# A change to a kernel

A Trainium2 kernel in raw Bass. Each change is traced through the code before it is run; then its result is given, and at the end why.

## The inputs

The reference program's inputs, by name, type and shape:

~~~text
x: float32 [16, 512, 128]
adj: float32 [512, 512]
L0_gnn_alpha_train: float32 [512]
L0_gnn_w: float32 [128, 128]
L0_gnn_d: float32 [128]
L0_gnn_fc_in_w: float32 [128, 128]
L0_gnn_fc_in_b: float32 [128]
L0_ffn_router_w: float32 [8, 128]
L0_ffn_w1: float32 [8, 128, 128]
L0_ffn_b1: float32 [8, 128]
L0_ffn_w2: float32 [8, 128, 128]
L0_ffn_b2: float32 [8, 128]
~~~

## The kernel

This version passes the check below. Parts that the changes do not touch are left out, as marked.

~~~python
import concourse.bass as bass
from concourse import mybir
from contextlib import ExitStack
from math import comb as binomial
FP32 = mybir.dt.float32
F32R = mybir.dt.float32r
I32 = mybir.dt.int32
ALU = mybir.AluOpType
ACT = mybir.ActivationFunctionType
AX = mybir.AxisListType
P = 128
STEPS = 8
DT = 1.0 / STEPS
EPS = 1e-5
BABY = 3
LAG = 4
LOW_DVE = (0, 3, 4, 8, 15)
RING = 5
def build(nc, x, adj, alpha, w, d, fc_w, fc_b, router_w, w1, b1, w2, b2, comb_rows, out):
    B, N, D = x.shape
    E = router_w.shape[0]
    NT = N // P
    GB = 2
    GROUPS = B // GB
    T = NT * GB
    ITEMS = GB * E
    W = GB * D
    C = 2 * E
    V = 5 * E
    K = STEPS + 1
    assert D == P and K == BABY * BABY and N == 512
    ctx = ExitStack()
    with ctx:
        def sb(name, shape, dt=FP32):
            return ctx.enter_context(nc.sbuf_tensor(name, shape, dt))
        def sem(name):
            return ctx.enter_context(nc.semaphore(name))
        ident = sb("ident", [P, P])
        ident_dt = sb("ident_dt", [P, P])
        alpha_rows = sb("alpha_rows", [NT, P])
        rows = sb("rows", [E + 2 + E, P])
        cols = sb("cols", [P, NT + E + 2 + E])
        A_COL, B1_COL, D_COL, FB_COL, RT_COL = 0, NT, NT + E, NT + E + 1, NT + E + 2
        node = sb("node", [P, 6, NT])
        ones = sb("ones", [P, P], F32R)
        dclip = sb("dclip", [P, 1])
        w_raw = sb("w_raw", [P, 2, P])
        wT = sb("wT", [P, 2, P])
        LT = sb("LT", [P, BABY, 2, NT, N], F32R)
        M = sb("M", [P, 2, BABY, BABY, D], F32R)
        bias = sb("bias", [P, NT, BABY, D])
        w1s = sb("w1s", [P, 2, E, D], F32R)
        w2s = sb("w2s", [P, 2, E, D], F32R)
        b2s = sb("b2s", [GB * V, GB, D], F32R)
        rts = sb("rts", [P, C], F32R)
        rank_i = sb("rank_i", [P, T, E], I32)
        rank = sb("rank", [P, T, E])
        nhalf = sb("nhalf", [P, T])
        xn = sb("xn", [P, NT, GB, D])
        xg = sb("xg", [P, NT, GB, D])
        x0 = sb("x0", [P, NT, GB, D])
        x0s = sb("x0s", [P, 2, NT, GB, D], F32R)
        GT = sb("GT", [P, GB, BABY, 2, N], F32R)
        y1s = GT[:, 1].rearrange("p i s n -> p (i s n)")[:, 0:2 * T * D] \
            .rearrange("p (s t b c) -> p s t b c", s=2, t=NT, b=GB)
        Q = sb("Q", [P, BABY, NT, GB, D])
        y1 = Q[:, 2]
        x1 = Q[:, 0]
        w12_raw = Q[:, 0:2].rearrange("p k t b c -> p k (t b) c")
        Rp = Q[:, 2].rearrange("p t b c -> p (t b) c")
        scr = sb("scr", [P, 2, K, D])
        SK = scr[:, 0]
        crep = scr[:, 1]
        z = scr[:, 0, 0:T, :].rearrange("p (t b) c -> p t b c", b=GB)
        res = scr[:, 1, 0:T, :].rearrange("p (t b) c -> p t b c", b=GB)
        bn = sb("bn", [P, 2, T, 6])
        mv = sb("mv", [P, 2, 3, T])
        ve = sb("ve", [P, 2, T])
        rstd = sb("rstd", [P, 2, T])
        zT = sb("zT", [P, 2, GB, N], F32R)
        zT_next = sb("zT_next", [P, 2, N], F32R)
        rt = sb("rt", [P, 6, T, E])
        rm = sb("rm", [P, 10, T])
        cc = sb("cc", [P, T, 5, E])
        combT = sb("combT", [GB * V, N], F32R)
        comb_out = sb("comb_out", [GB * V, N])
        work = sb("work", [P, 5, N])
        hid = work[:, 0:2]
        scaled = work[:, 2:5]
        Lnat = work[:, 0:4]
        scs = sb("scs", [P, RING, 2, N], F32R)
        Lns = scs[:, 0:NT, :, :].rearrange("p r s n -> p s r n")
        y2s = scs[:, 0:NT].rearrange("p r s n -> p (r s n)")[:, 0:2 * T * D] \
            .rearrange("p (s t b c) -> p s t b c", s=2, t=NT, b=GB)
        yT = sb("yT", [P, N])
        outs = sb("outs", [P, GB, NT, D])
        b2_raw = yT[0:GB * V, :].rearrange("p (s b c) -> p s b c", s=2, c=D)
        b2_high = outs[0:GB * V, 0, 0:GB, :]
        v2_diag = outs[:, 1]
        def rep(i):
            if i % E < 6:
                return GT[:, i // E].rearrange("p i s n -> p (i s) n")[:, i % E, :].bitcast(FP32)
            return Q[:, 1 + i // E].rearrange("p t b c -> p (t b c)").rearrange("p (r n) -> p r n", n=N)[:, i % E - 6, :]
        bank = [ctx.enter_context(nc.psum_tensor(f"bank{i}", [P, 512], FP32)) for i in range(8)]
        rows_in, alpha_in, w_in, fc_in, w12_in, b2_in = (
            sem(n) for n in ("rows_in", "alpha_in", "w_in", "fc_in", "w12_in", "b2_in"))
        adj_in = [sem(f"adj_in{t}") for t in range(NT)]
        adj_scaled = sem("adj_scaled")
        pool_const, pool_own = sem("pool_const"), sem("pool_own")
        rows_t, w_t, cols_ready, sig_exp = sem("rows_t"), sem("w_t"), sem("cols_ready"), sem("sig_exp")
        node_ready = sem("node_ready")
        set_own = sem("set_own")
        lnat_ready, lnat_hi, lnat_lo = sem("lnat_ready"), sem("lnat_hi"), sem("lnat_lo")
        wt_ready, weff_mm = sem("wt_ready"), sem("weff_mm")
        pow_mm, pow_ready = sem("pow_mm"), sem("pow_ready")
        lt_mm, lt_hi, lt_lo = sem("lt_mm"), sem("lt_hi"), sem("lt_lo")
        fr_mm, crep_mm, crep_ready = sem("fr_mm"), sem("crep_mm"), sem("crep_ready")
        m_sum, m_hi, m_lo = sem("m_sum"), sem("m_hi"), sem("m_lo")
        ones_ready, v2_mm, v2_read = sem("ones_ready"), sem("v2_mm"), sem("v2_read")
        wsp_hi, wsp_lo = sem("wsp_hi"), sem("wsp_lo")
        small_ready, b2_zero = sem("small_ready"), sem("b2_zero")
        x_in = [sem(f"x_in{b}") for b in range(GB)]
        xg_copied = sem("xg_copied")
        ln_own = [sem("ln1_own"), sem("ln2_own")]
        ln_ve = [sem("ln1_ve"), sem("ln2_ve")]
        ln_rstd = [sem("ln1_rstd"), sem("ln2_rstd")]
        x0_ready = sem("x0_ready")
        x0_hi, x0_lo = sem("x0_hi"), sem("x0_lo")
        x0t_mm, x0t_hi, x0t_lo = sem("x0t_mm"), sem("x0t_hi"), sem("x0t_lo")
        gt_mm, gt_hi, gt_lo = sem("gt_mm"), sem("gt_hi"), sem("gt_lo")
        q_mm, q_ready = sem("q_mm"), sem("q_ready")
        y2_hi, y2_lo = sem("y2_hi"), sem("y2_lo")
        y1_mm, y1_add = sem("y1_mm"), sem("y1_add")
        y1_hi, y1_lo = sem("y1_hi"), sem("y1_lo")
        xq_ready = sem("xq_ready")
        h8_mm, x1_add = sem("h8_mm"), sem("x1_add")
        z_ready, res_ready = sem("z_ready"), sem("res_ready")
        zt_mm, zt_hi, zt_lo = sem("zt_mm"), sem("zt_hi"), sem("zt_lo")
        zt_moved = sem("zt_moved")
        lg_mm, rt_own, rt_pre, rt_exp, comb_ready = (sem(n) for n in ("lg_mm", "rt_own", "rt_pre", "rt_exp", "comb_ready"))
        ct_mm, ct_copied, ct_high = sem("ct_mm"), sem("ct_copied"), sem("ct_high")
        comb_stored = sem("comb_stored")
        rep_in = [sem(f"rep_in{k}") for k in range(5)]
        up_mm, gelu_done, sc_ready = sem("up_mm"), sem("gelu_done"), sem("sc_ready")
        sc_hi, down_mm = sem("sc_hi"), sem("down_mm")
        sc_lo_pool, sc_lo_dve = sem("sc_lo_pool"), sem("sc_lo_dve")
        yt_copied, ot_mm = sem("yt_copied"), sem("ot_mm")
        out_add = sem("out_add")
        out_stored = sem("out_stored")
        LN_OWN = T + 2
        RT_OWN = 23
        GT_BANK = [2, 3, 0, 1]
        Y1_BANK = [2, 3, 0, 1]
        H8_BANK = [4, 5, 6, 7]
        REP_ITEMS = [0, 2, 6, 8, 14]
        Z_ITEM = 11
        UP_BANK, SUM_BANK = [4, 5, 6], [0, 1]
        X0_BANK, X0_SETUP = [0, 5], [6, 7]
        CREP_BANK, FR_BANK, V2_BANK = [1, 2, 3], [2, 0, 7], 2
        ZT_BANK, OT_BANK, LG_BANK, CT_BANK = [7, 3], [2, 6], 7, 7
        x_v = x.rearrange("(g b) (t p) c -> g b p t c", b=GB, p=P)
        out_v = out.rearrange("(g b) (t p) c -> g b p t c", b=GB, p=P)
        def of_group(v, g, b):
            return v[bass.ds(g, 1), b, :, :, :].rearrange("o p t c -> p (o t) c")
        def q_tile(i):
            return (i // 2) % GB, 2 * (i // 4) + i % 2
        def zt_part(s, b):
            return zT_next[:, s, :] if b == GB - 1 else zT[:, s, b, :]
        def wait_low(engine, h, i):
            by_dve = sum(k <= i for k in LOW_DVE)
            if i in LOW_DVE:
                engine.wait_ge(sc_lo_dve, len(LOW_DVE) * h + by_dve)
            else:
                engine.wait_ge(sc_lo_pool, (ITEMS - len(LOW_DVE)) * h + i + 1 - by_dve)
        block = ctx.enter_context(nc.Block())
        @block.sync
        def _(sp):
# ... lines 178 to 180 left out
            def load_x(g):
                for b in range(GB):
                    sp.dma_start(xn[:, :, b, :], of_group(x_v, g, b)).then_inc(x_in[b], 16)
            def next_x(g):
                sp.wait_ge(x0_ready, g)
                sp.wait_ge(xg_copied, g)
                load_x(g)
            def store(h):
                for b in range(GB):
                    sp.wait_ge(out_add, 1 + GB * h + b + 1)
                    sp.dma_start(of_group(out_v, h, b), outs[:, b, :, :]).then_inc(out_stored, 16)
            load_x(0)
            for t in range(NT):
                sp.dma_start(Lnat[:, t, :], adj[t * P:(t + 1) * P, :]).then_inc(adj_in[t], 16)
            sp.dma_start(w_raw[:, 0, :], w).then_inc(w_in, 16)
            for k, src in ((D_COL, d), (FB_COL, fc_b)):
                sp.dma_start(rows[k - NT:k - NT + 1, :], src.rearrange("(o p) -> o p", o=1)).then_inc(rows_in, 16)
            for k, src in ((B1_COL, b1), (RT_COL, router_w)):
                sp.dma_start(rows[k - NT:k - NT + E, :], src).then_inc(rows_in, 16)
            sp.dma_start(w_raw[:, 1, :], fc_w).then_inc(fc_in, 16)
            sp.dma_start(w12_raw[:, 0], w1.rearrange("e c f -> c e f")).then_inc(w12_in, 16)
            sp.dma_start(w12_raw[:, 1], w2.rearrange("e f c -> f e c")).then_inc(w12_in, 16)
# ... lines 203 to 207 left out
            def replicate(h, k, count, b, e):
                first = rep(b * E + e)
                dst = bass.AP(first.tensor, first.offset, [list(first.ap[0]), [N, count], [1, N]])
                src = comb_rows[bass.ds(h, 1), b, e:e + count, :].rearrange("o e n -> (o e) n").partition_broadcast(P)
                sp.dma_start(dst, src).then_inc(rep_in[k], 16)
            def expert_weights(h, g=None):
                sp.wait_ge(ct_copied, h + 1)
                for b in range(GB):
                    sp.dma_start(comb_rows[bass.ds(h, 1), b, :, :].rearrange("o e n -> (o e) n"),
                                 comb_out[b * V + 4 * E:(b + 1) * V, :]).then_inc(comb_stored, 16)
                if g is not None:
                    sp.wait_ge(q_ready, T * g + T)
                else:
                    sp.wait_ge(sc_ready, ITEMS * h)
                sp.wait_ge(comb_stored, 32 * h + 32)
                replicate(h, 0, 2, 0, 0)
                replicate(h, 1, 4, 0, 2)
                if g is not None:
                    sp.wait_ge(y1_add, NT * g + NT)
                replicate(h, 2, 2, 0, 6)
                if g is not None:
                    sp.wait_ge(h8_mm, NT * g + NT)
                replicate(h, 3, 6, 1, 0)
# ... lines 231 to 244 left out
        def _(pool):
            nc.gpsimd.memset(ident[:, :], 0.0).then_inc(pool_own, 1)
            pool.wait_ge(pool_own, 1)
            nc.gpsimd.affine_select(out=ident[:, :], in_=ident[:, :], compare_op=ALU.not_equal, fill=1.0,
                                    base=0, pattern=[[-1, P]], channel_multiplier=1).then_inc(pool_const, 1)
            nc.gpsimd.iota(rank_i[:, :, :], pattern=[[0, T], [-1, E]], base=E, channel_multiplier=0)
# ... lines 251 to 254 left out
            def inverse_root(n, g):
                pool.wait_ge(ln_ve[n], g + 1)
                nc.gpsimd.tensor_tensor(rstd[:, n, :], ve[:, n, :], nhalf[:, :], ALU.pow).then_inc(ln_rstd[n], 1)
            def low_x0(g):
                for b in range(GB):
                    pool.wait_ge(x0_hi, GB * g + b + 1)
                    nc.gpsimd.tensor_tensor(x0s[:, 1, :, b], x0[:, :, b], x0s[:, 0, :, b].bitcast(FP32),
                                            ALU.subtract).then_inc(x0_lo, 1)
            def item_low(h, i):
                pool.wait_ge(sc_hi, ITEMS * h + i + 1)
                nc.gpsimd.tensor_tensor(scs[:, i % RING, 1, :], scaled[:, i % 3, :],
                                        scs[:, i % RING, 0, :].bitcast(FP32), ALU.subtract).then_inc(sc_lo_pool, 1)
            def residual(h):
                pool.wait_ge(z_ready, h + 1)
                pool.wait_ge(out_add, 1 + GB * h)
                nc.gpsimd.tensor_tensor(res, x1, z, ALU.add).then_inc(res_ready, 1)
# ... lines 271 to 277 left out
            def iteration(g, first=False, final=False):
# ... lines 279 to 287 left out
                if first:
                    inverse_root(1, g)
                else:
                    for i in range(ITEMS):
                        if i not in LOW_DVE:
                            item_low(g - 1, i)
# ... lines 294 to 299 left out
            residual(GROUPS - 1)
            for i in range(ITEMS):
                if i not in LOW_DVE:
                    item_low(GROUPS - 1, i)
        @block.scalar
        def _(act):
            def high(dst, src):
                return nc.scalar.activation(dst, src, ACT.Copy)
            act.wait_ge(cols_ready, 1)
            nc.scalar.activation(node[:, 0, :], cols[:, A_COL:A_COL + NT], ACT.Exp, scale=-1.0).then_inc(sig_exp, 1)
            def high_x0(g):
                act.wait_ge(x0_ready, g + 1)
                for b in range(GB):
                    high(x0s[:, 0, :, b], x0[:, :, b]).then_inc(x0_hi, 1)
            def copy_x(g):
                act.wait_ge(x0_ready, g + 1)
                if not (isinstance(g, int) and g == 0):
                    act.wait_ge(xq_ready, g)
                high(xg[:, :, :, :], xn[:, :, :, :]).then_inc(xg_copied, 1)
            def high_x0t(g, banks=X0_BANK):
                for b in range(GB):
                    act.wait_ge(x0t_mm, GB * g + b + 1)
                    high(GT[:, b, 0, 0, :], bank[banks[b]][:, :]).then_inc(x0t_hi, 1)
            def high_gt(g, k, turn):
                act.wait_ge(gt_mm, 2 * GB * g + turn + 1)
                high(GT[:, k // 2, 1 + k % 2, 0, :], bank[GT_BANK[k]][:, :]).then_inc(gt_hi, 1)
            def high_lt(k, tiles=range(NT)):
                for a in tiles:
                    act.wait_ge(lt_mm, NT * k + a + 1)
                    high(LT[:, k, 0, a, :], bank[4 + a][:, :]).then_inc(lt_hi, 1)
# ... lines 330 to 349 left out
            act.wait_ge(m_sum, BABY)
            high(M[:, 0], SK.rearrange("p (j i) c -> p j i c", i=BABY)).then_inc(m_hi, 1)
            high_lt(2)
            def copy_sum(h, b):
                act.wait_ge(down_mm, ITEMS * h + E * (b + 1))
                if b:
                    act.wait_ge(ot_mm, GB * h + b)
                high(yT[:, :], bank[SUM_BANK[b]][:, :]).then_inc(yt_copied, 1)
            def high_z(g, b):
                act.wait_ge(zt_mm, GB * g + b + 1)
                high(zt_part(0, b), bank[ZT_BANK[b]][:, :]).then_inc(zt_hi, 1)
            def route_exp(h):
                act.wait_ge(rt_pre, h + 1)
                nc.scalar.activation(rt[:, 1], rt[:, 0], ACT.Exp).then_inc(rt_exp, 1)
            def move_zt(h):
                act.wait_ge(zt_lo, GB * h + GB)
                high(zT[:, :, GB - 1, :], zT_next[:, :, :]).then_inc(zt_moved, 1)
            def copy_comb(h):
                act.wait_ge(ct_mm, h + 1)
                if not (isinstance(h, int) and h == 0):
                    act.wait_ge(comb_stored, 32 * h)
                high(comb_out[:, :], bank[CT_BANK][0:GB * V, :]).then_inc(ct_copied, 1)
                high(combT[:, :], bank[CT_BANK][0:GB * V, :]).then_inc(ct_high, 1)
            def item_high(h, i):
                act.wait_ge(sc_ready, ITEMS * h + i + 1)
                if i >= RING:
                    act.wait_ge(down_mm, ITEMS * h + i - RING + 1)
                high(scs[:, i % RING, 0, :], scaled[:, i % 3, :]).then_inc(sc_hi, 1)
            def experts(h, g=None, more=False):
                for i in range(ITEMS):
                    act.wait_ge(up_mm, ITEMS * h + i + 1)
                    if i >= 2:
                        act.wait_ge(sc_ready, ITEMS * h + i - 1)
                    e = i % E
                    nc.scalar.activation(hid[:, i % 2, :], bank[UP_BANK[i % 3]][:, :], ACT.Gelu,
                                         bias=cols[:, B1_COL + e:B1_COL + e + 1]).then_inc(gelu_done, 1)
                    if i >= 1:
                        item_high(h, i - 1)
                    if i == Z_ITEM + 1 and g is not None:
                        high_z(g, 0)
                    if i == Z_ITEM + 2:
                        if g is not None:
                            high_z(g, 1)
                        copy_sum(h, 0)
                item_high(h, ITEMS - 1)
                if g is not None:
                    route_exp(g)
                if more:
                    high_x0t(g + 1)
                copy_sum(h, 1)
            def iteration(g, first=False, final=False):
# ... lines 401 to 415 left out
                if first:
# ... lines 417 to 422 left out
                    route_exp(g)
                else:
                    experts(g - 1, g, not final)
                    if not final:
# ... lines 427 to 436 left out
        def _(dve):
            v = nc.vector
            def low(dst, src, hi):
                return v.tensor_tensor(dst, src, hi.bitcast(FP32), ALU.subtract)
            def ln_stats(n, g, src, t):
                v.bn_stats(bn[:, n, t, :], src[:, t // GB, t % GB, :]).then_inc(ln_own[n], 1)
            def ln_var(n, g):
# ... lines 444 to 448 left out
                dve.wait_ge(ln_own[n], LN_OWN * g + T + 1)
                v.tensor_tensor(mv[:, n, 1, :], mv[:, n, 1, :], mv[:, n, 1, :], ALU.mult)
                v.tensor_scalar(mv[:, n, 0, :], mv[:, n, 0, :], 0.5, None, ALU.mult)
                v.tensor_scalar(mv[:, n, 2, :], mv[:, n, 2, :], 1.0 / D, EPS, ALU.mult, ALU.add).then_inc(ln_own[n], 1)
                dve.wait_ge(ln_own[n], LN_OWN * g + T + 2)
                v.scalar_tensor_tensor(out=ve[:, n, :], in0=mv[:, n, 1, :], scalar=0.25, in1=mv[:, n, 2, :],
                                       op0=ALU.mult, op1=ALU.add).then_inc(ln_ve[n], 1)
            def ln_scale(n, dst, src, t):
                return v.tensor_scalar(dst[:, t // GB, t % GB, :], src[:, t // GB, t % GB, :],
                                       mv[:, n, 0, t:t + 1], rstd[:, n, t:t + 1], ALU.subtract, ALU.mult)
            def norm_x_stats(g, b):
                dve.wait_ge(x_in[b], 16 * g + 16)
                for t in range(NT):
                    ln_stats(0, g, xn, t * GB + b)
            def norm_x_scale(g, part, parts):
                if part == 0:
                    dve.wait_ge(ln_rstd[0], g + 1)
                for t in range(T * part // parts, T * (part + 1) // parts):
                    last = ln_scale(0, x0, xn, t)
                if part == parts - 1:
                    last.then_inc(x0_ready, 1)
            own = [0]
            def step(ins):
                own[0] += 1
                ins.then_inc(set_own, 1)
                dve.wait_ge(set_own, own[0])
            def low_lt(k, tiles=range(NT)):
                for a in tiles:
                    dve.wait_ge(lt_hi, NT * k + a + 1)
                    low(LT[:, k, 1, a, :], bank[4 + a][:, :], LT[:, k, 0, a, :]).then_inc(lt_lo, 1)
            def low_x0t(g, b, banks=X0_BANK):
                dve.wait_ge(x0t_hi, GB * g + b + 1)
                low(GT[:, b, 0, 1, :], bank[banks[b]][:, :], GT[:, b, 0, 0, :]).then_inc(x0t_lo, 1)
            def low_gt(g, k, turn):
                dve.wait_ge(gt_hi, 2 * GB * g + turn + 1)
                low(GT[:, k // 2, 1 + k % 2, 1, :], bank[GT_BANK[k]][:, :],
                    GT[:, k // 2, 1 + k % 2, 0, :]).then_inc(gt_lo, 1)
            def power_out(n, first, count, src):
                dve.wait_ge(pow_mm, n)
                v.tensor_copy(Rp[:, first - 1:first - 1 + count, :],
                              src[:, 0:count * P].rearrange("p (k c) -> p k c", c=P)).then_inc(pow_ready, 1)
            dve.wait_ge(rows_t, 1)
            v.tensor_copy(cols[:, 0:NT], bank[0][:, 0:NT]).then_inc(cols_ready, 1)
            dve.wait_ge(sig_exp, 1)
            step(v.tensor_scalar(node[:, 1, :], node[:, 0, :], 1.0, None, ALU.add))
            step(v.reciprocal(node[:, 2, :], node[:, 1, :]))
            v.tensor_scalar(node[:, 3, :], node[:, 2, :], DT * 0.5, None, ALU.mult).then_inc(node_ready, 1)
            step(v.tensor_scalar(node[:, 0, :], node[:, 2, :], -DT * 0.5, 1.0 - DT, ALU.mult, ALU.add))
            for b in range(GB):
                norm_x_stats(0, b)
            ln_var(0, 0)
            dve.wait_ge(pool_const, 1)
            def diagonal(t):
                dve.wait_ge(adj_scaled, t + 1)
                diag = Lnat[:, t, t * P:(t + 1) * P]
                v.scalar_tensor_tensor(out=diag, in0=ident[:, :], scalar=node[:, 0, t:t + 1],
                                       in1=diag, op0=ALU.mult, op1=ALU.add).then_inc(lnat_ready, 1)
            for t in range(NT):
                diagonal(t)
            norm_x_scale(0, 0, 1)
            low_lt(0, [0])
            for b in range(GB):
                dve.wait_ge(x0_hi, b + 1)
                low(x0s[:, 1, :, b], x0[:, :, b], x0s[:, 0, :, b]).then_inc(x0_lo, 1)
                low_lt(0, [b + 1])
            low_lt(0, range(GB + 1, NT))
            dve.wait_ge(rows_t, 2)
            dve.wait_ge(w_t, 1)
            v.tensor_copy(cols[:, NT:], bank[1][:, 2 * P:2 * P + E + 2 + E]).then_inc(cols_ready, 1)
            dve.wait_ge(cols_ready, 2)
            step(v.tensor_scalar(dclip[:, :], cols[:, D_COL:D_COL + 1], 0.0, 1.0, ALU.max, ALU.min))
            v.tensor_copy(wT[:, 0, :], bank[1][:, 0:P])
            v.tensor_scalar(wT[:, 1, :], bank[1][:, 0:P], dclip[:, :], None, ALU.mult).then_inc(wt_ready, 1)
            v.tensor_scalar(ident_dt[:, :], ident[:, :], DT, None, ALU.mult)
            v.tensor_scalar(ones[:, :], ident[:, :], 0.0, 1.0, ALU.mult, ALU.add).then_inc(ones_ready, 1)
            dve.wait_ge(weff_mm, 1)
            v.tensor_scalar(Rp[:, 0, :], bank[1][:, P:2 * P], DT, None, ALU.mult).then_inc(pow_ready, 1)
            low_gt(0, 0, 0)
            low_gt(0, 2, 1)
            power_out(1, 2, 1, bank[3])
            for b in range(GB):
                low_x0t(0, b, X0_SETUP)
            step(v.tensor_reduce(node[:, 4, :], Lnat, AX.X, ALU.add))
            power_out(2, 3, 2, bank[3])
            low_lt(1, [0])
            power_out(3, 5, 4, bank[1])
            def sum_powers(i):
                for k in range(STEPS - i):
                    last = v.scalar_tensor_tensor(out=SK[:, k, :], in0=Rp[:, i - 1, :], scalar=DT * binomial(k + i, i),
                                                  in1=ident_dt[:, :] if i == 1 else SK[:, k, :],
                                                  op0=ALU.mult, op1=ALU.add)
                step(last)
            dve.wait_ge(pow_ready, 4)
            sum_powers(1)
            low_lt(1, [1])
            sum_powers(2)
            low_lt(1, [2])
            for c in range(BABY):
                dve.wait_ge(crep_mm, c + 1)
                for r in range(BABY):
                    k = STEPS - (BABY * c + r)
                    last = v.tensor_scalar(crep[:, k, :], bank[CREP_BANK[c]][:, r * D:(r + 1) * D],
                                           float(binomial(STEPS, k)), None, ALU.mult)
                last.then_inc(crep_ready, 1)
            sum_powers(3)
            low_lt(1, [3])
            for i in range(4, STEPS):
                sum_powers(i)
            step(v.tensor_copy(rts[:, 0:E], cols[:, RT_COL:RT_COL + E]))
            low(rts[:, E:C], cols[:, RT_COL:RT_COL + E], rts[:, 0:E])
            dve.wait_ge(b2_in, 16 * 4 * GB)
            step(v.tensor_copy(b2_high.bitcast(F32R), b2_raw[:, 1]))
            step(v.tensor_tensor(b2_high, b2_raw[:, 1], b2_high, ALU.subtract))
            step(v.tensor_copy(b2s[:, :, :], b2_raw[:, 0]))
            v.tensor_tensor(b2s[:, :, :], b2s[:, :, :].bitcast(FP32), b2_high, ALU.add).then_inc(small_ready, 1)
            for c in range(BABY):
                dve.wait_ge(fr_mm, c + 1)
                for r in range(BABY):
                    k = STEPS - (BABY * c + r)
                    src = bank[FR_BANK[c]][:, r * D:(r + 1) * D]
                    if k == STEPS:
                        last = v.tensor_copy(SK[:, k, :], src)
                    else:
                        last = v.scalar_tensor_tensor(out=SK[:, k, :], in0=src, scalar=float(binomial(STEPS, k)),
                                                      in1=ident_dt[:, :] if k == STEPS - 1 else SK[:, k, :],
                                                      op0=ALU.mult, op1=ALU.add)
                last.then_inc(m_sum, 1)
                if c > 0:
                    low_gt(0, 2 * c - 1, 1 + c)
            dve.wait_ge(m_hi, 1)
            low(M[:, 1], SK.rearrange("p (j i) c -> p j i c", i=BABY), M[:, 0]).then_inc(m_lo, 1)
            low_lt(2, [0])
            def bias_term(i):
                cj = crep.rearrange("p (j i) c -> p j i c", i=BABY)
                for t in range(NT):
                    last = v.scalar_tensor_tensor(out=bias[:, t], in0=cj[:, :, i, :], scalar=node[:, 3 + i, t:t + 1],
                                                  in1=cj[:, :, 0, :] if i == 1 else bias[:, t],
                                                  op0=ALU.mult, op1=ALU.add)
                step(last)
            dve.wait_ge(crep_ready, BABY)
            bias_term(1)
            dve.wait_ge(v2_mm, 1)
            v.tensor_tensor(v2_diag, bank[V2_BANK][:, :].rearrange("p (t c) -> p t c", c=P),
                            ident[:, :].unsqueeze(1).to_broadcast([P, NT, P]), ALU.mult).then_inc(v2_read, 1)
            dve.wait_ge(v2_read, 1)
            step(v.tensor_reduce(node[:, 5, :], v2_diag, AX.X, ALU.add))
            bias_term(2)
            low_lt(2, range(1, NT))
            def route(h):
                def per_token(k):
                    return rm[:, k, :].unsqueeze(2).to_broadcast([P, T, E])
                def twice(a):
                    return a.unsqueeze(2).to_broadcast([P, T, 2, E])
                def largest(prob, k):
                    return [
                        lambda: v.tensor_reduce(rm[:, k, :], prob, AX.X, ALU.max),
                        lambda: v.tensor_tensor(rt[:, 5], prob, per_token(k), ALU.is_equal),
                        lambda: v.tensor_tensor(rt[:, 5], rt[:, 5], rank[:, :, :], ALU.mult),
                        lambda: v.tensor_reduce(rm[:, 9, :], rt[:, 5], AX.X, ALU.max),
                    ]
                lg = bank[LG_BANK][:, 0:T * C].rearrange("p (t s e) -> p t e s", s=2, e=E)
                before_exp = [
                    lambda: v.tensor_reduce(rt[:, 2], lg, AX.X, ALU.add),
                    lambda: v.tensor_reduce(rm[:, 0, :], rt[:, 2], AX.X, ALU.max),
                ]
                after_exp = [
                    lambda: v.tensor_reduce(rm[:, 1, :], rt[:, 1], AX.X, ALU.add),
                    lambda: v.reciprocal(rm[:, 2, :], rm[:, 1, :]),
                    lambda: v.tensor_tensor(rt[:, 0], rt[:, 1], per_token(2), ALU.mult),
                    *largest(rt[:, 0], 3),
                    lambda: v.tensor_tensor(rt[:, 3], rt[:, 5], per_token(9), ALU.is_equal),
                    lambda: v.scalar_tensor_tensor(out=rt[:, 2], in0=rt[:, 3], scalar=-2.0, in1=rt[:, 0],
                                                   op0=ALU.mult, op1=ALU.add),
                    *largest(rt[:, 2], 4),
                    lambda: v.tensor_tensor(rt[:, 4], rt[:, 5], per_token(9), ALU.is_equal),
                    lambda: v.tensor_tensor(rt[:, 3], rt[:, 3], rt[:, 4], ALU.add),
                    lambda: v.tensor_tensor(rm[:, 5, :], rm[:, 3, :], rm[:, 4, :], ALU.add),
                    lambda: v.tensor_scalar(rm[:, 6, :], rm[:, 5, :], 1e-12, None, ALU.max),
                    lambda: v.reciprocal(rm[:, 7, :], rm[:, 6, :]),
                    lambda: v.tensor_tensor(rt[:, 5], rt[:, 3], rt[:, 0], ALU.mult),
                    lambda: v.tensor_tensor(rt[:, 4], rt[:, 5], per_token(7), ALU.mult),
                    lambda: v.tensor_copy(cc[:, :, 0:4:2, :].bitcast(F32R), twice(rt[:, 4])),
                ]
                assert len(before_exp) + len(after_exp) == RT_OWN, len(before_exp) + len(after_exp)
                def step(n):
                    (before_exp + after_exp)[n]().then_inc(rt_own, 1)
                    dve.wait_ge(rt_own, RT_OWN * h + n + 1)
                def start():
                    dve.wait_ge(lg_mm, h + 1)
                    for n in range(len(before_exp)):
                        step(n)
                    v.tensor_tensor(rt[:, 0], rt[:, 2], per_token(0), ALU.subtract).then_inc(rt_pre, 1)
                def go_on(part, parts=4):
                    if part == 0:
                        dve.wait_ge(rt_exp, h + 1)
                    n, m = len(before_exp), len(after_exp)
                    for k in range(n + m * part // parts, n + m * (part + 1) // parts):
                        step(k)
                    if part == parts - 1:
                        v.tensor_copy(cc[:, :, 4, :], rt[:, 4])
                        v.tensor_tensor(cc[:, :, 1:4:2, :], twice(rt[:, 4]), cc[:, :, 0:4:2, :],
                                        ALU.subtract).then_inc(comb_ready, 1)
                return start, go_on
            def low_z(g, b):
                dve.wait_ge(zt_hi, GB * g + b + 1)
                low(zt_part(1, b), bank[ZT_BANK[b]][:, :], zt_part(0, b)).then_inc(zt_lo, 1)
            def add_out(h, b):
                dve.wait_ge(ot_mm, GB * h + b + 1)
                dve.wait_ge(res_ready, h + 1)
                dve.wait_ge(out_stored, 1 + 32 * h)
                v.tensor_tensor(outs[:, b, :, :], bank[OT_BANK[b]][:, :].rearrange("p (t c) -> p t c", c=D),
                                res[:, :, b, :], ALU.add).then_inc(out_add, 1)
            def scale_item(h, i):
                dve.wait_ge(gelu_done, ITEMS * h + i + 1)
                if i in REP_ITEMS:
                    dve.wait_ge(rep_in[REP_ITEMS.index(i)], 16 * h + 16)
                if i >= 3:
                    wait_low(dve, h, i - 3)
                v.tensor_tensor(scaled[:, i % 3, :], hid[:, i % 2, :], rep(i),
                                ALU.mult).then_inc(sc_ready, 1)
            def item_low(h, i):
                dve.wait_ge(sc_hi, ITEMS * h + i + 1)
                low(scs[:, i % RING, 1, :], scaled[:, i % 3, :], scs[:, i % RING, 0, :]).then_inc(sc_lo_dve, 1)
            def norm_x1(g, part):
                if part in (1, 2):
# ... lines 674 to 679 left out
                elif 6 <= part < 9:
# ... lines 681 to 684 left out
                    if part == 8:
                        last.then_inc(z_ready, 1)
            def experts(h, g=None, more=False):
                for i in range(ITEMS):
                    scale_item(h, i)
                    if i - 1 in LOW_DVE:
                        item_low(h, i - 1)
                    if g is not None:
                        norm_x1(g, i)
                    if i in (Z_ITEM + 1, Z_ITEM + 2) and g is not None:
                        low_z(g, i - Z_ITEM - 1)
                if ITEMS - 1 in LOW_DVE:
                    item_low(h, ITEMS - 1)
                add_out(h, 0)
                if g is not None:
                    route_start, route_on = route(g)
                    route_start()
                if more:
# ... lines 703 to 705 left out
                    low_gt(g + 1, 0, 0)
                elif g is not None:
                    for part in range(4):
                        route_on(part)
# ... lines 710 to 714 left out
            def iteration(g, first=False, final=False):
# ... lines 716 to 721 left out
                def low_y2(p):
                    dve.wait_ge(y2_hi, 2 * g + p + 1)
                    low(y2s[:, 1, 2 * p:2 * p + 2], Q[:, 2, 2 * p:2 * p + 2],
                        y2s[:, 0, 2 * p:2 * p + 2]).then_inc(y2_lo, 1)
                if first:
                    dve.wait_ge(wsp_lo, 2)
                else:
                    dve.wait_ge(res_ready, g)
                for i in range(T):
# ... lines 731 to 743 left out
                def low_y1(t):
                    dve.wait_ge(y1_hi, NT * g + t + 1)
                    low(y1s[:, 1, t], y1[:, t], y1s[:, 0, t]).then_inc(y1_lo, 1)
# ... lines 747 to 764 left out
                if first:
# ... lines 766 to 778 left out
                    route_on(1)
                else:
                    experts(g - 1, g, not final)
            iteration(0, first=True)
# ... lines 783 to 787 left out
        def _(pe):
            def mm3(dst, wh, wl, xh, xl, start, stop):
                pe.matmul(dst, wh, xh, start=start, stop=False)
                pe.matmul(dst, wh, xl, start=False, stop=False)
                return pe.matmul(dst, wl, xh, start=False, stop=stop)
            def nodes_product_tile(k, t):
                b, pw = k // 2, k % 2
                last = mm3(bank[GT_BANK[k]][:, :], x0s[:, 0, t, b, :], x0s[:, 1, t, b, :],
                           LT[:, pw, 0, t, :], LT[:, pw, 1, t, :], t == 0, t == NT - 1)
                if t == NT - 1:
                    last.then_inc(gt_mm, 1)
            def nodes_product(k):
                for t in range(NT):
                    nodes_product_tile(k, t)
            def transpose_x0(b, banks=X0_BANK):
                for t in range(NT):
                    last = pe.transpose(bank[banks[b]][:, t * P:(t + 1) * P], x0[:, t, b, :], ident[:, :])
                last.then_inc(x0t_mm, 1)
            def times_powers(dst, left, c):
                first = BABY * c
                if first == 0:
                    pe.matmul(dst[:, 0:D], left, ident[:, :], start=True, stop=True)
                    first = 1
                return pe.matmul(dst[:, (first - BABY * c) * D:BABY * D], left, Rp[:, first - 1:BABY * (c + 1) - 1, :],
                                 start=True, stop=True)
            def power_tile(k, a):
                for t in range(NT):
                    c = slice(a * P, (a + 1) * P)
                    last = mm3(bank[4 + a][:, :], Lns[:, 0, t, c], Lns[:, 1, t, c],
                               LT[:, k - 1, 0, t, :], LT[:, k - 1, 1, t, :], t == 0, t == NT - 1)
                last.then_inc(lt_mm, 1)
            pe.wait_ge(pool_const, 1)
            pe.wait_ge(alpha_in, 16)
            pe.transpose(bank[0][:, 0:NT], alpha_rows[:, :], ident[0:NT, 0:NT]).then_inc(rows_t, 1)
            for t in range(NT):
                pe.wait_ge(lnat_ready, t + 1)
                for a in range(NT):
                    last = pe.transpose(bank[4 + a][:, t * P:(t + 1) * P], Lnat[:, t, a * P:(a + 1) * P], ident[:, :])
                    if t == NT - 1:
                        last.then_inc(lt_mm, 1)
# ... lines 828 to 832 left out
            R = E + 2 + E
            pe.transpose(bank[1][:, 2 * P:2 * P + R], rows[:, :], ident[0:R, 0:R]).then_inc(rows_t, 1)
            pe.wait_ge(w_in, 16)
            pe.transpose(bank[1][:, 0:P], w_raw[:, 0, :], ident[:, :]).then_inc(w_t, 1)
            pe.wait_ge(x0_lo, GB)
            nodes_product(2)
            pe.wait_ge(wt_ready, 1)
            pe.matmul(bank[1][:, P:2 * P], wT[:, 1, :], wT[:, 0, :], start=True, stop=True).then_inc(weff_mm, 1)
            for b in range(GB):
                transpose_x0(b, X0_SETUP)
# ... lines 843 to 858 left out
            def feature_powers(c):
                times_powers(bank[FR_BANK[c]], w_raw[:, 1, :], c).then_inc(fr_mm, 1)
            pe.wait_ge(fc_in, 16)
            pe.wait_ge(crep_ready, 2)
# ... lines 863 to 882 left out
            def horner(src, banks, done, ready, parts):
                for tiles, count in parts:
                    pe.wait_ge(ready, count)
                    for t in range(NT):
                        yield tiles, t
                        for m in tiles:
                            c = slice(t * P, (t + 1) * P)
                            last = mm3(bank[banks[t]][:, 0:W], LT[:, 2, 0, m, c], LT[:, 2, 1, m, c],
                                       src[:, 0, m], src[:, 1, m], m == 0, m == NT - 1)
                        if tiles[-1] == NT - 1:
                            last.then_inc(done, 1)
            def logits(h):
                pe.wait_ge(zt_lo, GB * h + GB)
                for t in range(T):
                    for s in range(2):
                        c = slice((t // GB) * P, (t // GB + 1) * P)
                        last = pe.matmul(bank[LG_BANK][:, t * C:(t + 1) * C], zt_part(s, t % GB)[:, c], rts[:, :],
                                         start=(s == 0), stop=(s == 1))
                last.then_inc(lg_mm, 1)
            def transpose_comb(h):
                pe.wait_ge(comb_ready, h + 1)
                for t in range(NT):
                    last = pe.transpose(bank[CT_BANK][0:GB * V, t * P:(t + 1) * P],
                                        cc[:, t * GB:(t + 1) * GB, :, :].rearrange("p b k e -> p (b k e)"), ident[:, :])
                last.then_inc(ct_mm, 1)
            def transpose_z(g, b):
                pe.wait_ge(z_ready, g + 1)
                for t in range(NT):
                    last = pe.transpose(bank[ZT_BANK[b]][:, t * P:(t + 1) * P], z[:, t, b, :], ident[:, :])
                last.then_inc(zt_mm, 1)
            def transpose_out(h, b):
                pe.wait_ge(yt_copied, GB * h + b + 1)
                for t in range(NT):
                    last = pe.transpose(bank[OT_BANK[b]][:, t * P:(t + 1) * P], yT[:, t * P:(t + 1) * P], ident[:, :])
                last.then_inc(ot_mm, 1)
            def experts(h, g=None, more=False):
                for s in range(ITEMS + LAG):
                    if s < ITEMS:
                        b, e = s // E, s % E
                        if s >= 3:
                            pe.wait_ge(gelu_done, ITEMS * h + s - 2)
                        elif g is not None:
                            pe.wait_ge(x1_add, NT * g + s + 1)
                        elif UP_BANK[s] in OT_BANK:
                            pe.wait_ge(out_add, 1 + GB * h)
                        if s == E:
                            pe.wait_ge(zt_moved, h + 1)
                        mm3(bank[UP_BANK[s % 3]][:, :], w1s[:, 0, e, :], w1s[:, 1, e, :],
                            zT[:, 0, b, :], zT[:, 1, b, :], True, True).then_inc(up_mm, 1)
                        if e == LAG - 1:
                            pe.matmul(bank[SUM_BANK[b]][:, :], b2s[:, b, :], combT[:, :], start=True, stop=False)
                    if s == Z_ITEM and g is not None:
                        transpose_z(g, 0)
                    if s == Z_ITEM + 1 and g is not None:
                        transpose_z(g, 1)
                    if s == ITEMS - 1 and g is not None:
                        logits(g)
                    if s == ITEMS and more:
                        pe.wait_ge(x0_ready, g + 2)
                        transpose_x0(0)
                    if s == ITEMS + 1 and more:
                        pe.wait_ge(gelu_done, ITEMS * h + ITEMS - 2)
                        transpose_x0(1)
                    i = s - LAG
                    if i >= 0:
                        b, e = i // E, i % E
                        wait_low(pe, h, i)
                        mm3(bank[SUM_BANK[b]][:, :], w2s[:, 0, e, :], w2s[:, 1, e, :],
                            scs[:, i % RING, 0, :], scs[:, i % RING, 1, :], False, e == E - 1).then_inc(down_mm, 1)
                    if s == E + LAG + 3:
                        transpose_out(h, 0)
                if more:
                    pe.wait_ge(x0_lo, GB * (g + 1) + GB)
                    pe.wait_ge(out_add, 1 + GB * h + 1)
                    nodes_product(0)
                transpose_out(h, 1)
                if more:
                    nodes_product(1)
                    pe.wait_ge(x0t_lo, GB * g + 2 * GB)
                    nodes_product(2)
            def iteration(g, first=False, final=False):
                if not first:
                    nodes_product(3)
                else:
                    pe.wait_ge(m_lo, 1)
                    pe.wait_ge(v2_read, 1)
                for i in range(T):
                    b, t = q_tile(i)
                    if i in (0, 2):
                        pe.wait_ge(gt_lo, 2 * GB * g + (2 * GB if first else 2 * b + 2))
                    if i >= 4:
                        pe.wait_ge(q_ready, T * g + i - 3)
                    dst = bank[GT_BANK[i % 4]][:, 0:BABY * D]
                    c = slice(t * P, (t + 1) * P)
                    for k in range(BABY):
                        last = mm3(dst, GT[:, b, k, 0, c], GT[:, b, k, 1, c], M[:, 0, :, k, :], M[:, 1, :, k, :],
                                   k == 0, k == BABY - 1)
                    last.then_inc(q_mm, 1)
                    if i == NT - 1 and not first:
                        transpose_comb(g - 1)
                if first:
                    pe.wait_ge(lt_lo, BABY * NT)
                    pe.wait_ge(small_ready, 1)
                for tiles, t in horner(y2s, Y1_BANK, y1_mm, y2_lo, [((0, 1), 2 * g + 1), ((2, 3), 2 * g + 2)]):
                    if tiles[0] == 0:
                        pe.wait_ge(q_ready, T * g + NT + t + 1)
                if not first:
                    pe.wait_ge(ct_high, g)
                for _ in horner(y1s, H8_BANK, h8_mm, y1_lo,
                                [((0,), NT * g + 1), ((1,), NT * g + 2), ((2, 3), NT * g + 4)]):
                    pass
                if first:
                    pe.wait_ge(x0_ready, g + 2)
                    transpose_x0(0)
                    pe.wait_ge(x1_add, NT * g + 2)
                    transpose_x0(1)
                    pe.wait_ge(x0_lo, GB * (g + 2))
                    nodes_product(0)
                    nodes_product(1)
                    transpose_z(g, 0)
                    pe.wait_ge(x0t_lo, GB * (g + 2))
                    nodes_product(2)
                    pe.wait_ge(gt_lo, 2 * GB * (g + 1) + 2)
                    transpose_z(g, 1)
                    logits(g)
                else:
                    experts(g - 1, g, not final)
            iteration(0, first=True)
            with pe.Fori(1, GROUPS - 1) as g:
                iteration(g)
            iteration(GROUPS - 1, final=True)
            transpose_comb(GROUPS - 1)
            pe.wait_ge(ct_high, GROUPS)
            experts(GROUPS - 1)
_INS = ['x', 'adj', 'L0_gnn_alpha_train', 'L0_gnn_w', 'L0_gnn_d', 'L0_gnn_fc_in_w', 'L0_gnn_fc_in_b',
        'L0_ffn_router_w', 'L0_ffn_w1', 'L0_ffn_b1', 'L0_ffn_w2', 'L0_ffn_b2']
def kernel(**inputs):
# ... lines 1020 to 1025 left out
    for name in _INS:
        a = _np.ascontiguousarray(inputs[name])
        arrays[f"in_{name}_dram"] = a
        args.append(nc.dram_tensor(f"in_{name}_dram", a.shape, _mybir.dt.from_np(a.dtype), kind="ExternalInput").ap())
    shape = arrays["in_x_dram"].shape
    E, (B, N) = inputs["L0_ffn_router_w"].shape[0], shape[0:2]
    args.append(nc.dram_tensor("comb_rows", (B // 2, 2, E, N), _mybir.dt.float32, kind="Internal").ap())
    args.append(nc.dram_tensor("out_0_dram", shape, _mybir.dt.float32, kind="ExternalOutput").ap())
# ... lines 1034 to 1037 left out
~~~

## The check

Each version is built for the chip and then run in the instruction-level simulator with its race detector on. The run must end, and the outputs must be finite and agree with the reference within bounds. A version can fail by a data race, a semaphore race, a deadlock, NaN or inf, wrong values, a read of memory that it has not written, or a refusal by the build. The simulator fills memory that was never written with NaN and refuses most reads of bytes that still belong to an earlier tile.

## Change 1, to the kernel above

~~~diff
--- before.py
+++ after.py
@@ -13,9 +13,9 @@
 DT = 1.0 / STEPS
 EPS = 1e-5
 BABY = 3
-LAG = 4
+LAG = 5
 LOW_DVE = (0, 3, 4, 8, 15)
-RING = 5
+RING = 6
 def build(nc, x, adj, alpha, w, d, fc_w, fc_b, router_w, w1, b1, w2, b2, comb_rows, out):
     B, N, D = x.shape
     E = router_w.shape[0]
@@ -36,7 +36,6 @@
         def sem(name):
             return ctx.enter_context(nc.semaphore(name))
         ident = sb("ident", [P, P])
-        ident_dt = sb("ident_dt", [P, P])
         alpha_rows = sb("alpha_rows", [NT, P])
         rows = sb("rows", [E + 2 + E, P])
         cols = sb("cols", [P, NT + E + 2 + E])
@@ -44,8 +43,6 @@
         node = sb("node", [P, 6, NT])
         ones = sb("ones", [P, P], F32R)
         dclip = sb("dclip", [P, 1])
-        w_raw = sb("w_raw", [P, 2, P])
-        wT = sb("wT", [P, 2, P])
         LT = sb("LT", [P, BABY, 2, NT, N], F32R)
         M = sb("M", [P, 2, BABY, BABY, D], F32R)
         bias = sb("bias", [P, NT, BABY, D])
@@ -88,6 +85,8 @@
         hid = work[:, 0:2]
         scaled = work[:, 2:5]
         Lnat = work[:, 0:4]
+        w_raw = work[:, 4, 0:2 * P].rearrange("p (k c) -> p k c", c=P)
+        wT = work[:, 4, 2 * P:4 * P].rearrange("p (k c) -> p k c", c=P)
         scs = sb("scs", [P, RING, 2, N], F32R)
         Lns = scs[:, 0:NT, :, :].rearrange("p r s n -> p s r n")
         y2s = scs[:, 0:NT].rearrange("p r s n -> p (r s n)")[:, 0:2 * T * D] \
@@ -96,6 +95,7 @@
         outs = sb("outs", [P, GB, NT, D])
         b2_raw = yT[0:GB * V, :].rearrange("p (s b c) -> p s b c", s=2, c=D)
         b2_high = outs[0:GB * V, 0, 0:GB, :]
+        ident_dt = outs[:, 0, GB, :]
         v2_diag = outs[:, 1]
         def rep(i):
             if i % E < 6:
@@ -519,7 +519,7 @@
             step(v.tensor_scalar(dclip[:, :], cols[:, D_COL:D_COL + 1], 0.0, 1.0, ALU.max, ALU.min))
             v.tensor_copy(wT[:, 0, :], bank[1][:, 0:P])
             v.tensor_scalar(wT[:, 1, :], bank[1][:, 0:P], dclip[:, :], None, ALU.mult).then_inc(wt_ready, 1)
-            v.tensor_scalar(ident_dt[:, :], ident[:, :], DT, None, ALU.mult)
+            v.tensor_scalar(ident_dt, ident[:, :], DT, None, ALU.mult)
             v.tensor_scalar(ones[:, :], ident[:, :], 0.0, 1.0, ALU.mult, ALU.add).then_inc(ones_ready, 1)
             dve.wait_ge(weff_mm, 1)
             v.tensor_scalar(Rp[:, 0, :], bank[1][:, P:2 * P], DT, None, ALU.mult).then_inc(pow_ready, 1)
@@ -535,7 +535,7 @@
             def sum_powers(i):
                 for k in range(STEPS - i):
                     last = v.scalar_tensor_tensor(out=SK[:, k, :], in0=Rp[:, i - 1, :], scalar=DT * binomial(k + i, i),
-                                                  in1=ident_dt[:, :] if i == 1 else SK[:, k, :],
+                                                  in1=ident_dt if i == 1 else SK[:, k, :],
                                                   op0=ALU.mult, op1=ALU.add)
                 step(last)
             dve.wait_ge(pow_ready, 4)
@@ -570,7 +570,7 @@
                         last = v.tensor_copy(SK[:, k, :], src)
                     else:
                         last = v.scalar_tensor_tensor(out=SK[:, k, :], in0=src, scalar=float(binomial(STEPS, k)),
-                                                      in1=ident_dt[:, :] if k == STEPS - 1 else SK[:, k, :],
+                                                      in1=ident_dt if k == STEPS - 1 else SK[:, k, :],
                                                       op0=ALU.mult, op1=ALU.add)
                 last.then_inc(m_sum, 1)
                 if c > 0:
@@ -949,7 +949,7 @@
                         wait_low(pe, h, i)
                         mm3(bank[SUM_BANK[b]][:, :], w2s[:, 0, e, :], w2s[:, 1, e, :],
                             scs[:, i % RING, 0, :], scs[:, i % RING, 1, :], False, e == E - 1).then_inc(down_mm, 1)
-                    if s == E + LAG + 3:
+                    if s == ITEMS - 1:
                         transpose_out(h, 0)
                 if more:
                     pe.wait_ge(x0_lo, GB * (g + 1) + GB)
~~~

### Trace

1. The hunks, in order.
 - `LAG` 4→5 and `RING` 5→6: PE skew of the down products; `scs` slots `i % RING`; `item_high`'s `down_mm` wait; the `e == LAG - 1` bias matmul.
 - Tensor `ident_dt` removed; tensors `w_raw` and `wT` removed.
 - `w_raw`, `wT` become halves of `work[:, 4]`, which is also `scaled` slot 2.
 - `ident_dt` becomes `outs[:, 0, GB, :]`.
 - Three uses of `ident_dt[:, :]` become `ident_dt`.
 - `transpose_out(h, 0)` moves from `s == E + LAG + 3` to `s == ITEMS - 1`.

2. Sizes. The item tables (`REP_ITEMS` up to 14, six rows of `GT` per b) give E=8, so ITEMS=16, T=8, V=40. Space is close enough to add in bytes per partition.
 - ident, alpha_rows, rows, ones 2048; cols 88; node 96; dclip 4: 2236.
 - LT 49152, M 9216, bias 6144, w1s and w2s 16384, b2s 1024, rts 64: 84220.
 - rank_i and rank 512, nhalf 32, xn/xg/x0 12288, x0s 8192, GT 24576, Q 12288: 142108.
 - scr 9216, bn 384, mv 192, ve and rstd 128, zT 8192, zT_next 4096: 164316.
 - rt 1536, rm 320, cc 1280, combT and comb_out 4096, work 10240: 181788.
 - scs 6·2·512·4 = 24576, yT 2048, outs 4096: 212508.
 The Trainium skill's SBUF page gives about 208 KiB usable, about 212,800 bytes. That leaves about 300 bytes. Rounding each tensor up to 32 bytes adds 36 (cols to 96, dclip to 32). The total still fits, narrowly.

3. `work[:, 4]` holds 512 fp32: `w_raw` takes 0:256 and `wT` 256:512, so they do not overlap, and `Lnat = work[:, 0:4]` stops before them. `work` is declared ahead of the views. The loads still write `w_raw[:, 0, :]` and `w_raw[:, 1, :]` and increment `w_in` and `fc_in`; PE waits `w_in` ≥ 16 and `fc_in` ≥ 16 before its printed reads. `wT` is written by DVE with `wt_ready`, which PE awaits.

4. Can `scaled` slot 2 be overwritten while `w_raw` is still needed? Its first writer is `scale_item(0, 2)` in group 0's experts, behind `gelu_done`, hence behind `up_mm` from PE matmuls issued after the whole setup. `feature_powers` is the last printed reader of `w_raw[:, 1, :]`; DVE also waits `fr_mm` up to 3. The tensor page says matmuls complete in program order, so every setup read on PE is over. Some setup PE lines are left out, but they stand earlier on that same queue.

5. `ident_dt` is `outs[:, 0, 2, :]`, 128 columns. `b2_high` is `outs[0:80, 0, 0:2, :]` and `v2_diag` is `outs[:, 1]`: disjoint from it. This matters because the b2 steps run between `sum_powers(1)` and the last read, at `k == STEPS - 1` in the `m_sum` loop. DVE writes `ident_dt` first, and several `step(...)` waits on later DVE completions (the `tensor_reduce` into `node[:, 4, :]`, for one) precede the first read, so the strict FIFO has finished the write. The next printed writer of `outs[:, 0]` is `add_out`, on DVE far later; stores wait for `out_add`. The AP is [P, 128] and needs no further indexing.

6. Ring of six. Item i writes slot i%6; `item_high` for i ≥ 6 waits `down_mm` ≥ 16h + i − 5, meaning item i−6 is done: item 6 needs count 1, item 10 count 5, item 15 count 10. Pool or DVE `item_low` follows `sc_hi`, so the low half is covered too. Across groups, slots 0..5 last hold items 12, 13, 14, 15, 10, 11. New highs wait for a gelu whose up matmul stands after every earlier down matmul on PE.

7. Does `y2s`, now over slots 0 and 1, meet items 12 and 13 still being read? `y2s` takes 2048 of the 4096 elements of slots 0..3, so exactly slots 0 and 1. It copies `Q[:, 2]`, produced after `q_mm`; those matmuls are issued after all down products of the preceding experts. The wait in ACT's y2 code is left out, but its data comes after `q_mm`. The next overwrite, item 0's high, follows `up_mm`, behind `horner(y2s, ...)` on PE. `Lns` keeps slots 0..3 and is setup only.

8. Could the longer skew make a cycle? At s PE does up(s), then down(s−5).
 - s=5: up(5) needs gelu 2, then down(0) needs low 0.
 - s=11: down(6) needs low 6. ACT's `item_high(12)`, after gelu(13), needs down(6), and up(13) already stands after s=11.
 - In general `item_high(i)` needs down(i−6), done at s=i−1, and follows gelu(i+1), which needs up(i+1). The wait looks backward only.
 - s=20: down(15), with `e == E - 1` giving stop.

9. The bias matmul with `start=True` now falls at e=4: s=4 for bank 0, s=12 for bank 1. First downs are s=5 and s=13, so start still precedes accumulation, and one group uses each bank at a time. Bank 0's earlier y1 contents were read before `x1_add`, which PE awaits at s=0..2; in the tail experts the earlier sum was awaited by `yt_copied`.

10. `transpose_out(h, 0)` stays at trip 15 (8+4+3=15 before; the old formula with LAG 5 would give 16). Its place matters, since `transpose_x0(0)` writes bank 0 at s=16 and `copy_sum(h, 0)` reads bank 0. At s=15 PE waits `yt_copied` ≥ 2h+1 first. ACT copies at i=13 after `down_mm` ≥ 16h+8, and down(7) is at s=12. `high_z(g, 1)` before it needs `transpose_z(g, 1)` at s=12. No circle closes here.

11. At s=15 `logits(g)` waits `zt_lo`, from DVE at i=12 and 13; scale 13 needs gelu 13, up(13) issued. At s=16 the `x0_ready` wait stands with downs 0..10 issued. Even if DVE must finish item 15 first, `item_high(15)` needs only down(9). `add_out(h, 0)` needs `ot_mm` from s=15. At s=17 bank 5 is guarded by `gelu_done` ≥ 16h+14, item 13, its last user. Parts of `experts`, `norm_x1` and Pool's iteration are left out; no printed wait asks for a later down product before `copy_sum(h, 1)`.

12. Weighing: no fault found. The riskiest new access is `transpose_x0(0)` into bank 0 against `copy_sum(h, 0)`, closed by `pe.wait_ge(yt_copied, GB * h + b + 1)` at s=15; next is the room of about 300 bytes, which suffices. The forecast is a pass, with remaining doubt in the left-out lines and allocator padding.

Verdict before the run: it passes the check (chance of passing: 88 in 100).

### Result

The version passed the check.

## Why change 1 passed

A near version failed with a data race:

~~~text
PsumBankConflict: PSUM bank conflict (core 0): PE WRITE(bank0) and the earlier Activation READ(bank0) both use PSUM bank 0, partitions 0-31, and nothing orders them: the earlier instruction is Activation instruction #90 and engine PE is only synchronized with Activation instructions through #89.
Prior Instruction I-659 : ACT Activation wait:S[down_mm]>=R[Activation_tmp_592] out=[dt.float32@yT_set:[[512, 128], [1, 512]]] in=[dt.float32@bank0_set:[[512, 128], [1, 512]], 0, 1, 0] func=ActivationFunctionType.Copy  update:S[yt_copied]++1
[cut]
~~~

From that version to this one:

~~~diff
--- before.py
+++ after.py
@@ -950,5 +950,5 @@
                         mm3(bank[SUM_BANK[b]][:, :], w2s[:, 0, e, :], w2s[:, 1, e, :],
                             scs[:, i % RING, 0, :], scs[:, i % RING, 1, :], False, e == E - 1).then_inc(down_mm, 1)
-                    if s == E + LAG + 3:
+                    if s == ITEMS - 1:
                         transpose_out(h, 0)
                 if more:
~~~

The riskiest place is PSUM bank 0 at the end of `experts`. ACT's `copy_sum(h, 0)` reads `bank[SUM_BANK[0]]`, and at `s == ITEMS` PE's `transpose_x0(0)` writes `bank[X0_BANK[0]]`; both are bank 0. The only printed PE wait for that read is `pe.wait_ge(yt_copied, GB * h + b + 1)` inside `transpose_out`.

In the near version the call stood at `s == E + LAG + 3`, which with LAG 5 is 8+5+3 = 16. In trip 16 the code issues `transpose_x0(0)` before it reaches the `transpose_out` line, so PE overwrote the bank ahead of the wait. The message names the ACT copy from bank0 to yT that updates `yt_copied`, and says PE is ordered only through ACT instruction #89, one short of it. The cut text does not show the PE write; it is likely `transpose_x0(0)`. #89 is likely `high_z(g, 1)`, printed just before the copy.

`if s == ITEMS - 1:` puts the wait in trip 15, as 8+4+3 did in the passing kernel. No cycle follows: `copy_sum(h, 0)` needs down products through item 7, issued in trip 12.

The rule that two engines must not use one bank and quadrant unordered comes from the message, and the Trainium skill's PSUM page agrees. The page also says the chip raises `PSUM_COLLISION` when two such accesses meet in time; that is not run here.

The trace in hindsight. Step 10 decided it: it saw that the old formula gives 16, that `transpose_x0(0)` writes bank 0 there, and that the `yt_copied` wait must come first. The near run confirms exactly that pair's ACT side. Recounted, the space total in step 2 (212508 of about 212,800 bytes), the ring waits in steps 6 and 8, and the trips in steps 9 to 11 all hold.

Step 5 is false in one count: only one `step(...)` wait, the one on the `tensor_reduce` into `node[:, 4, :]`, stands between the write of `ident_dt` and its first read, followed by `dve.wait_ge(pow_ready, 4)`, which also waits on DVE's own later work; its conclusion holds. Step 7 rested on ACT's unseen y2 wait, step 9 on the unseen y1 addition, steps 4 and 11 on other left-out setup and iteration lines. The pass settles that the allocation fits and, in the simulator, that those lines bring no race or deadlock; it says nothing about the chip.

To carry over. When a software pipeline's lag grows, recompute every trip number derived from it, and check that a call carrying the only wait on a PSUM bank's reader is still issued before the next writer of that bank, including writers earlier in the same trip.
